# Convolutional attention, self-attention and soft expert routing over four batches

A Trainium2 kernel in Tile, and a series of changes to it. Each change is traced through the code, then its result is given.

`tile_unshifted` takes four batches through a convolutional attention layer (layer 0), a self-attention layer (layer 1) and a soft routing of tokens to experts. Keys and values of a whole sequence live in pool `seq` under tags `"k"` and `"v"`, two slots each, and blocks of 512 columns pass through the pools `blk`, `att` and `prep` and through DRAM tiles such as `e1`. `stage` steps the attention of one batch and layer and, between its steps, advances generators with side work such as `conv`, `attn_keys` or `route`; each step ends in `tc.no_sync_barrier()`, which keeps later work from being scheduled ahead of earlier work. Semaphore waits come from the tracked accesses of each tile, and a slot is handed on once every access to its tile is done.

## The inputs

The reference program's inputs, by name, type and shape:

~~~text
x: float32 [4, 128, 64, 64]
L0_conv_w1: float32 [64, 128]
L0_conv_b1: float32 [64]
L0_conv_a1: float32 []
L0_conv_w2: float32 [64, 128]
L0_conv_b2: float32 [64]
L0_conv_a2: float32 []
L0_conv_wa: float32 [128, 128]
L0_conv_ba: float32 [128]
L0_conv_aa: float32 []
L1_attn_Wq: float32 [128, 128]
L1_attn_Wk: float32 [128, 128]
L1_attn_Wv: float32 [128, 128]
L1_ffn_gate_w: float32 [64, 128]
L1_ffn_gate_b: float32 [64]
L1_ffn_weight1: float32 [64, 129, 512]
L1_ffn_weight2: float32 [64, 513, 128]
~~~

## The kernel

This version passes the check below. Parts that the changes do not touch are left out, as marked.

~~~python
from collections import deque
from contextlib import ExitStack
import concourse.bass as bass
import concourse.tile as tile
from concourse import mybir
from concourse.masks import make_identity
from concourse._compat import with_exitstack
F32 = mybir.dt.float32
AF = mybir.ActivationFunctionType
ALU = mybir.AluOpType
AX = mybir.AxisListType
PSUM = bass.MemoryType.PSUM
P = 128
BLK = 512
GN_EPS = 1e-5
LN_EPS = 1e-5
SCORE_COLS = {0: (slice(0, P),), 1: (slice(0, P // 2), slice(P // 2, P))}
@with_exitstack
def tile_unshifted(
    ctx: ExitStack, tc: tile.TileContext, a: dict, out: bass.AP, all_sum, all_inv, top_sum, top_inv
):
    nc = tc.nc
    x = a["x"]
    B, C, S = x.shape
    E, D1, H = a["weight1"].shape
    O = a["weight2"].shape[2]
    CR = a["w12T"].shape[1] // 2
    assert C == P and D1 == P + 1 and O == P and 2 * CR == P and 2 * E == P and B == 4
    NB = S // BLK
    NJ = S // P
    SUB = BLK // P
    NP = NJ // 2
    NG = NP // 2
    NHC = H // P
    GS = C // 32
    const = ctx.enter_context(tc.tile_pool(name="const", bufs=1))
    keep = ctx.enter_context(tc.tile_pool(name="keep", bufs=1))
    small = ctx.enter_context(tc.tile_pool(name="small", bufs=2))
    dram = ctx.enter_context(tc.tile_pool(name="dram", bufs=1, space=bass.MemoryType.DRAM))
    ps_sc = ctx.enter_context(tc.tile_pool(name="ps_sc", bufs=2, space=PSUM))
    ps_av = ctx.enter_context(tc.tile_pool(name="ps_av", bufs=1, space=PSUM))
    ps_ms = ctx.enter_context(tc.tile_pool(name="ps_ms", bufs=2, space=PSUM))
    seq = ctx.enter_context(tc.tile_pool(name="seq", bufs=2))
    ends = {name: ctx.enter_context(ExitStack()) for name in ("blk", "att", "prep")}
    pools = {
        name: ends[name].enter_context(tc.tile_pool(name=name, bufs=2, side=side))
        for name, side in (("blk", "left"), ("att", "right"), ("prep", "right"))
    }
    of_pool = {"q": "att", "xs": "prep", "xn": "prep", "ye": "prep", "te": "prep"}
    def sc_tile(name):
        return ps_sc.tile([P, 2, BLK], F32, tag="sc", name=name)
    def ms_tile(name):
        return ps_ms.tile([P, BLK], F32, tag="ms", name=name)
    def block_tile(tag, name, bufs=2):
        pool = pools[of_pool.get(tag, "blk")]
        return pool.tile([P, BLK], F32, tag=tag, name=name, bufs=bufs)
    def dram_tile(shape, name):
        return dram.tile(shape, F32, tag=name, name=name)
# ... lines 59 to 63 left out
    first_pair = dram_tile([P, S], "first_pair")
    e1 = [[dram_tile([CR, BLK], f"e1_{b}_{n}") for n in range(NB)] for b in range(B)]
    def load_block(tag, src, name, bufs):
        t = block_tile(tag, name, bufs)
        nc.sync.dma_start(out=t, in_=src)
        return t
    def x_of(b, n):
        return x[b][:, bass.ts(n, BLK)]
    first_x = seq.tile([P, S], F32, tag="v", name="first_x")
    for i, q in enumerate((nc.sync, nc.scalar, nc.sync, nc.scalar)):
        part = bass.ts(i, S // 4)
        q.dma_start(out=first_x[:, part], in_=x[0][:, part])
    def const_load(name, shape, src):
        t = const.tile(shape, F32, tag=name, name=name)
        nc.scalar.dma_start(out=t, in_=src)
        return t
    w12 = const_load("w12", [P, 2 * CR], a["w12T"])
    b12 = const_load("b12", [P, 1], a["b12"])
    a12 = const.tile([P, 1], F32, tag="a12", name="a12")
    for i, al in enumerate(("a1", "a2")):
        nc.scalar.dma_start(
            out=a12[i * CR : (i + 1) * CR, :], in_=a[al].partition_broadcast(CR)
        )
    wa = const_load("wa_sb", [P, C], a["waT"])
# ... lines 88 to 93 left out
    gate_b = const.tile([P, 1], F32, tag="gate_b", name="gate_b")
    w2b = const.tile([P, O], F32, tag="w2b", name="w2b")
# ... lines 96 to 99 left out
    ident = const.tile([P, P], F32, tag="ident", name="ident")
    make_identity(nc, ident)
    ones = const.tile([P, P], F32, tag="ones", name="ones")
    nc.gpsimd.memset(ones, 1.0)
    mhalf = const.tile([P, SUB], F32, tag="mhalf", name="mhalf")
    nc.gpsimd.memset(mhalf, -0.5)
    last = const.tile([P, P], F32, tag="last", name="last")
# ... lines 107 to 111 left out
    unfold = const.tile([P, P], F32, tag="unfold", name="unfold")
    nc.gpsimd.tensor_sub(unfold, ident, last)
    avg_g = const.tile([P, P], F32, tag="avg_g", name="avg_g")
# ... lines 115 to 124 left out
    def inv_sqrt(dst, var, eps, k, name):
        v = small.tile([P, SUB], F32, tag="iv", name=f"{name}_v")
        y = small.tile([P, SUB], F32, tag="iy", name=f"{name}_y")
        z = small.tile([P, SUB], F32, tag="iz", name=f"{name}_z")
        nc.vector.tensor_scalar(v[:, :k], var, eps, None, op0=ALU.add)
        nc.gpsimd.tensor_tensor(y[:, :k], v[:, :k], mhalf[:, :k], op=ALU.pow)
        nc.vector.tensor_mul(z[:, :k], y[:, :k], y[:, :k])
        nc.vector.tensor_mul(z[:, :k], z[:, :k], v[:, :k])
        nc.vector.tensor_scalar(z[:, :k], z[:, :k], -0.5, 1.5, op0=ALU.mult, op1=ALU.add)
        nc.vector.tensor_mul(dst, y[:, :k], z[:, :k])
    gn = {}
    def group_norm(b, first=None):
        st = small.tile([P, NB, 6], F32, tag="gn_st", name=f"gn_st{b}")
        def pair(i):
            if i == NB // 2:
                return []
            if first is not None:
                return [first[:, bass.ts(2 * i + h, BLK)] for h in range(2)]
            return [
                load_block("xs", x_of(b, 2 * i + h), f"g{b}_{2 * i + h}", 4) for h in range(2)
            ]
        coming = pair(0)
        yield
        for i in range(NB // 2):
            blocks, coming = coming, pair(i + 1)
            for h in range(2):
                nc.vector.bn_stats(out=st[:, 2 * i + h, :], in_=blocks[h])
            yield
        mv = small.tile([P, 2], F32, tag="gn_mv", name=f"gn_mv{b}")
        nc.vector.bn_aggr(out=mv, in_=st.rearrange("p n s -> p (n s)"))
        yield
        pm = ms_tile(f"gn_pm{b}")
        nc.tensor.matmul(pm[:, 0:1], lhsT=avg_g, rhs=mv[:, 0:1], start=True, stop=True)
        ab = const.tile([P, 2], F32, tag=f"gn{b}", name=f"gn{b}")
        nc.vector.tensor_copy(ab[:, 0:1], pm[:, 0:1])
        d = small.tile([P, 2], F32, tag="gn_d", name=f"gn_d{b}")
        nc.vector.tensor_sub(d[:, 0:1], mv[:, 0:1], ab[:, 0:1])
        nc.vector.scalar_tensor_tensor(
            d[:, 1:2], in0=d[:, 0:1], scalar=d[:, 0:1], in1=mv[:, 1:2], op0=ALU.mult, op1=ALU.add
        )
        yield
        pv = ms_tile(f"gn_pv{b}")
        nc.tensor.matmul(pv[:, 0:1], lhsT=avg_g, rhs=d[:, 1:2], start=True, stop=True)
        inv_sqrt(ab[:, 1:2], pv[:, 0:1], GN_EPS, 1, f"gn{b}")
        gn[b] = ab
        yield
    def prelu(outs, y, t, alpha):
        nc.vector.tensor_scalar(t, y, 0.0, alpha, op0=ALU.min, op1=ALU.mult)
        for o, part in outs:
            nc.vector.scalar_tensor_tensor(
                o, in0=part(y), scalar=0.0, in1=part(t), op0=ALU.max, op1=ALU.add
            )
    def normed(b, xb, name):
        xn = block_tile("xn", name)
        nc.vector.tensor_scalar(
            xn, xb, gn[b][:, 0:1], gn[b][:, 1:2], op0=ALU.subtract, op1=ALU.mult
        )
        return xn
    keys, values, queries, resid = {}, {}, {}, {}
    def spread_query(b, n, src):
        queries[b, 0, n] = q = block_tile("q", f"e1_{b}_{n}")
        for h in range(2):
            nc.sync.dma_start(out=q[h * CR : (h + 1) * CR, :], in_=src)
    def conv(b, whole=None):
        kA = seq.tile([P, NP, P], F32, tag="k", name=f"e2_{b}")
        vT = seq.tile([P, NJ, C], F32, tag="v", name=f"asm{b}")
        keys[b, 0], values[b, 0] = kA, vT
        def block(n):
            if whole is None:
                return load_block("xs", x_of(b, n), f"ck{b}_{n}", 4)
            return whole[:, bass.ts(n, BLK)]
        xb = block(0)
        for n in range(NB):
            xn = normed(b, xb, f"xk{b}_{n}")
            if n + 1 < NB:
                xb = block(n + 1)
            yield
            pe = ms_tile(f"pe{b}_{n}")
            nc.tensor.matmul(pe, lhsT=w12, rhs=xn, start=True, stop=True)
            y, t = block_tile("ye", f"ye{b}_{n}"), block_tile("te", f"te{b}_{n}")
            nc.scalar.activation(y, pe, AF.Identity, bias=b12)
            prelu([(y, lambda z: z)], y, t, a12)
            y4 = y[CR:, :].rearrange("c (p h t) -> c p h t", h=2, t=P)
            for h in range(2):
                nc.sync.dma_start(
                    out=kA[h * CR : (h + 1) * CR, bass.ts(n, SUB // 2), :], in_=y4[:, :, h, :]
                )
            if whole is not None and n == 0:
                spread_query(b, n, y[:CR, :])
            else:
                nc.sync.dma_start(out=e1[b][n], in_=y[:CR, :])
            yield
            pa = ms_tile(f"pa{b}_{n}")
            for s in range(SUB):
                nc.tensor.matmul(
                    pa[:, bass.ts(s, P)], lhsT=xn[:, bass.ts(s, P)], rhs=wa, start=True, stop=True
                )
            y2, t2 = block_tile("ye", f"ya{b}_{n}"), block_tile("te", f"ta{b}_{n}")
            y3 = y2.rearrange("p (s c) -> p s c", c=C)
            nc.vector.tensor_tensor(
                y3, pa.rearrange("p (s c) -> p s c", c=C),
                ba.unsqueeze(1).to_broadcast([P, SUB, C]), op=ALU.add,
            )
            prelu(
                [(vT[:, bass.ts(n, SUB), :], lambda z: z.rearrange("p (s c) -> p s c", c=C))],
                y2, t2, aa,
            )
            yield
    def conv_query(b, n):
        resid[b, 0, n] = load_block("xq", x_of(b, n), f"xq{b}_{n}", 4)
        if (b, 0, n) not in queries:
            spread_query(b, n, e1[b][n])
        yield
    SQ = 32
    def turn(src, t):
        nc.vector.transpose(t, src)
        for q in range(P // SQ):
            yield q, t[bass.ts(q, SQ), :].rearrange("i (s t j) -> i s t j", s=SUB, j=SQ)
    def turn_to_tokens(src, t, dst):
        d = dst.rearrange("(t i) s c -> i s t c", i=SQ)
        for q, part in turn(src, t):
            nc.sync.dma_start(out=d[:, :, :, bass.ts(q, SQ)], in_=part)
    def turn_to_channels(src, t, dst):
        d = dst.rearrange("(t i) (s q j) -> i s t q j", i=SQ, s=SUB, j=SQ)
        for q, part in turn(src, t):
            nc.sync.dma_start(out=d[:, :, :, q, :], in_=part)
    def norm_tokens(src, dst, name):
        nch = dst.shape[2]
        st = small.tile([P, SUB, 6], F32, tag="ln_st", name=f"{name}_st")
        mv = small.tile([P, SUB, 2], F32, tag="ln_mv", name=f"{name}_mv")
        rs = small.tile([P, SUB], F32, tag="ln_rs", name=f"{name}_rs")
        for s in range(SUB):
            nc.vector.bn_stats(out=st[:, s, :], in_=src[:, s, :])
        for s in range(SUB):
            nc.vector.bn_aggr(out=mv[:, s, :], in_=st[:, s, :])
        inv_sqrt(rs, mv[:, :, 1], LN_EPS, SUB, name)
        for s in range(SUB):
            nc.vector.tensor_scalar(
                dst[:, s, :], src[:, s, :nch], mv[:, s, 0:1], rs[:, s : s + 1],
                op0=ALU.subtract, op1=ALU.mult,
            )
    def to_channels(src, dst, name):
        pt = ms_tile(f"{name}_c")
        for s in range(SUB):
            nc.tensor.transpose(pt[:, bass.ts(s, P)], src[:, s, :], ident)
        nc.scalar.copy(dst, pt)
    def attn_keys(b):
        kA = seq.tile([P, S], F32, tag="k", name=f"t{b}")
        vT = seq.tile([P, NJ, C], F32, tag="v", name=f"tt{b}")
        keys[b, 1], values[b, 1] = kA, vT
        nc.gpsimd.memset(vT[:, :, C - 1 : C], 1.0)
        def load_keys(n):
            nc.sync.dma_start(out=kA[:, bass.ts(n, BLK)], in_=t1[b][n])
        def load_tokens_of(n):
            return load_block("xs", x1T[b][n].rearrange("p s c -> p (s c)"), f"ak{b}_{n}", 4)
        xb = load_tokens_of(0)
        for n in range(NB):
            yield
            norm_tokens(
                xb.rearrange("p (s c) -> p s c", c=C), vT[:, bass.ts(n, SUB), : C - 1],
                f"l1_{b}_{n}",
            )
            if n + 1 < NB:
                xb = load_tokens_of(n + 1)
            yield
            turn_to_channels(
                vT[:, bass.ts(n, SUB), :].rearrange("p s c -> p (s c)"),
                block_tile("te", f"kt{b}_{n}"), t1[b][n],
            )
            yield
# ... lines 295 to 298 left out
    HC = C // 2
    mixed = {}
    def mix_values(b):
        vT = values[b, 1]
        mixed[b] = st = seq.tile([P, NP, 3, HC], F32, tag="mixed", name=f"mixed{b}", bufs=1)
        v4 = vT.rearrange("p (j h) c -> p j h c", h=2)
        for n in range(NB):
            ps = bass.ts(n, SUB // 2)
            a11, a21 = v4[:, ps, 0, :HC], v4[:, ps, 0, HC:]
            a12, a22 = v4[:, ps, 1, :HC], v4[:, ps, 1, HC:]
            s1, s2, s3 = (st[:, ps, i, :] for i in range(3))
            nc.gpsimd.tensor_add(s1, a21, a22)
            nc.gpsimd.tensor_sub(s2, s1, a11)
# ... lines 312 to 314 left out
    wqk = const.tile([P, P], F32, tag="wqk", name="wqk")
    wvd = const.tile([P, C + 1], F32, tag="wvd", name="wvd")
    def weights_qk():
        wT = []
        for nm, w in (("q", wqT), ("k", wkT)):
            pw = ms_tile(f"pw{nm}")
            nc.tensor.matmul(pw[:, :P], lhsT=w, rhs=unfold, start=True, stop=True)
            t = block_tile("te", f"w{nm}")[:, :P]
            nc.vector.tensor_copy(t, pw[:, :P])
            wT.append(t)
# ... lines 325 to 334 left out
    def attn_query(b, n):
        resid[b, 1, n] = load_block("xq", x1T[b][n].rearrange("p s c -> p (s c)"), f"xr{b}_{n}", 4)
        yield
        yield
        pq = ms_tile(f"pq{b}_{n}")
        for part in SCORE_COLS[1]:
            nc.tensor.matmul(
                pq[part, :], lhsT=wqk[:, part], rhs=keys[b, 1][:, bass.ts(n, BLK)],
                start=True, stop=True,
            )
        q = block_tile("q", f"q{b}_{n}")
        nc.scalar.copy(q, pq)
        queries[b, 1, n] = q
        yield
    avs, sums = {}, {}
    before = []
    def products():
        if not before:
            return
        b, layer, n, g, pts = before.pop()
        if g == 0:
            avs[b, layer, n] = ps_av.tile([P, 2, BLK], F32, tag="av", name=f"av{b}_{layer}_{n}")
        (rows_products if layer == 0 else mixed_products)(b, n, g, pts)
        if g == NG - 1:
            after.append(finish(b, layer, n))
    def rows_products(b, n, g, pts):
        for i, pt in enumerate(pts):
            for h in range(2):
                j = 2 * (2 * g + i) + h
                for r in range(2):
                    rows = bass.ts(r, CR)
                    nc.tensor.matmul(
                        avs[b, 0, n][:, r, :], lhsT=values[b, 0][rows, j, :], rhs=pt[rows, h, :],
                        start=(j == 0), stop=(j == NJ - 1),
                    )
    HB = BLK // 2
    def mix(pt, name):
        tt = pools["att"].tile([P, 2, BLK], F32, tag="sx", name=name, bufs=4).rearrange(
            "p h (q t) -> p (h q) t", q=2
        )
        p4 = pt.rearrange("p h (q t) -> p h q t", q=2)
        nc.vector.tensor_sub(tt[:, 0:2, :], p4[:, :, 1, :], p4[:, 0, :, :])
        nc.vector.tensor_add(p4[:, 0, 1, :], tt[:, 1, :], p4[:, 0, 0, :])
        nc.vector.tensor_sub(tt[:, 2, :], p4[:, 1, 0, :], p4[:, 0, 1, :])
        return p4, tt
    def mixed_products(b, n, g, pts):
        av = avs[b, 1, n].rearrange("p k (s t) -> p k s t", s=2)
        v, st = values[b, 1], mixed[b]
        def mm(half, bank, slot, lhsT, rhs, first, final):
            nc.tensor.matmul(
                av[bass.ts(half, HC), bank, slot, :], lhsT=lhsT, rhs=rhs, start=first, stop=final,
                skip_group_check=True,
            )
# ... lines 388 to 400 left out
    def attention(b, layer):
# ... lines 402 to 404 left out
        for n in range(NB):
            q = queries[b, layer, n]
            for g in range(NG):
# ... lines 408 to 423 left out
                for i, ps in enumerate(pss):
                    pt = pools["att"].tile(
# ... lines 426 to 435 left out
                elif g == 0:
                    sums[b, n] = pools["att"].tile(
# ... lines 438 to 446 left out
    def finish(b, layer, n):
        return (finish_conv if layer == 0 else finish_attn)(b, n)
    def finish_conv(b, n):
# ... lines 450 to 460 left out
        nc.tensor.matmul(pd, lhsT=ones, rhs=c1, start=True, stop=True)
        r = block_tile("inv", f"inv{nm}")
        nc.vector.reciprocal(r, pd)
        nc.gpsimd.tensor_mul(u, u, r)
        nc.gpsimd.tensor_add(all_inv, all_inv, r)
        xp = block_tile("xp", f"xp{nm}")
        nc.gpsimd.tensor_add(xp, resid.pop((b, 0, n)), u)
        yield
        turn_to_tokens(xp, block_tile("tb", f"xt{nm}"), x1T[b][n])
    def finish_attn(b, n):
        nm = f"{b}_1_{n}"
        av = avs.pop((b, 1, n))
        u, c0, c1 = (block_tile(t, f"{t}{nm}") for t in ("u", "c0", "c1"))
        sw = block_tile("sw", f"sw{nm}", 1)
        lo, hi = slice(0, HC), slice(HC, C)
        nc.scalar.copy(c0, av[:, 0, :])
# ... lines 477 to 486 left out
        yield
        xq = resid.pop((b, 1, n)).rearrange("p (s c) -> p s c", c=C)
        xT = block_tile("inv", f"xT{nm}").rearrange("p (s c) -> p s c", c=C)
        for k, (s0, ns) in enumerate(((0, 3), (3, 1))):
            pv = ms_tile(f"pv{nm}_{k}")[:, : ns * (C + 1)].rearrange("p (s c) -> p s c", c=C + 1)
# ... lines 492 to 508 left out
        tb = pools["blk"].tile([P, SUB, C], F32, tag="tb", name=f"tb{nm}")
        tg = block_tile("c1", f"tg{nm}")
        if b == B - 1 and n == NB - 1:
            norm_tokens(xT, tb, f"l2_{b}_{n}")
            nc.sync.dma_start(out=tokens[b][n], in_=tb)
            xp = block_tile("xp", f"xp{nm}")
            to_channels(xT, xp, f"x2_{b}_{n}")
            nc.sync.dma_start(out=x2[b][n], in_=xp)
            yield
            to_channels(tb, tg, f"l2_{b}_{n}")
        else:
            turn_to_channels(
                xT.rearrange("p s c -> p (s c)"), block_tile("xp", f"xt{nm}"), x2[b][n]
            )
            yield
            norm_tokens(xT, tb, f"l2_{b}_{n}")
            nc.sync.dma_start(out=tokens[b][n], in_=tb)
            turn_to_channels(
                tb.rearrange("p s c -> p (s c)"), block_tile("c0", f"tt{nm}"), t2[b][n]
            )
            yield
            yield
            nc.sync.dma_start(out=tg, in_=t2[b][n])
            yield
        yield
        if n == 0:
            if b % 2 == 0:
                M[b // 2] = keep.tile([P, S], F32, tag="M", name=f"M{b // 2}")
            cand[b] = small.tile([P, NB, 8], F32, tag="cand", name=f"cand{b}")
# ... lines 538 to 551 left out
    PAD = 32
    pooled = keep.tile([P, E, B], F32, tag="pooled", name="pooled")
    twin = const.tile([P, 2, E], F32, tag="twin", name="twin")
    for h in range(2):
        nc.gpsimd.tensor_add(twin[:, h, :], ident[:, :E], ident[:, E:])
    inv_tot = keep.tile([P, B // 2], F32, tag="inv_tot", name="inv_tot")
    def load_tokens(b, tok, n):
        nc.sync.dma_start(out=tok[:, bass.ts(n, SUB), :], in_=tokens[b][n])
    def route(b, take):
        hs = slice((b % 2) * E, (b % 2 + 1) * E)
        m = M[b // 2][hs, :]
        neg = small.tile([P, 1], F32, tag="r_neg", name=f"r_neg{b}")
        tot = small.tile([P, 4], F32, tag="r_tot", name=f"r_tot{b}")
        top = small.tile([P, 8], F32, tag="r_top", name=f"r_top{b}")
        nc.vector.max(out=top[hs, :], in_=cand[b][hs].rearrange("p n k -> p (n k)"))
        nc.vector.tensor_scalar(neg[hs, :], top[hs, 0:1], -1.0, None, op0=ALU.mult)
        z = take("z")[hs, :]
        nc.vector.match_replace(
            out=z, in_to_replace=top[hs, :], in_values=m, imm_value=-3.0e38
        )
        yield
        own = take("e")
        ex = m if own is None else own[hs, :]
        quarter = [bass.ts(i, S // 4) for i in range(4)]
        for i, part in enumerate(quarter):
# ... lines 577 to 581 left out
        inv = inv_tot[hs, b // 2 : b // 2 + 1]
        nc.vector.tensor_reduce(tot[hs, 0:1], tot[hs, :], axis=AX.X, op=ALU.add)
        nc.vector.reciprocal(inv, tot[hs, 0:1])
        subtract = nc.vector.tensor_sub if b == B - 1 else nc.gpsimd.tensor_sub
        for i, part in enumerate(quarter):
            nc.scalar.activation(z[:, part], z[:, part], AF.Exp, bias=neg[hs, :])
# ... lines 588 to 590 left out
        tok = take("tok")
        for n in range(NB - 1 if b == B - 1 else 0, NB):
            load_tokens(b, tok, n)
# ... lines 594 to 597 left out
        inv2 = small.tile([P, 1], F32, tag="r_inv2", name=f"inv2_{b}")
        nc.vector.tensor_copy(inv2, p2[:, 0:1])
        mT = take("mT")
        per = BLK // E
        def pool_tokens(pp, js):
            for j in js:
                nc.tensor.matmul(
                    pp[bass.ts(j % 2, E), :C], lhsT=mT[:, j, :], rhs=tok[:, j, :],
                    start=(j < 2), stop=(j >= NJ - 2),
                )
# ... lines 608 to 617 left out
        if b == 1:
            nc.sync.dma_start(out=first_pair, in_=M[0])
        halves = take("halves")[:, :C]
        nc.vector.tensor_scalar(halves, pp[:, :C], inv2, None, op0=ALU.mult)
        yield
        pq = ms_tile(f"pool{b}")
# ... lines 624 to 626 left out
    def run(gen):
        for _ in gen:
            pass
    def step_after():
        while after:
            try:
                next(after[0])
                return
            except StopIteration:
                after.popleft()
    def idle(k):
        for _ in range(k):
            yield
    def done_after(gen):
        yield from idle(NG + 1)
        yield from gen
    def chain(*gens):
        for g in gens:
            yield from g
    def query(b, layer, n):
        return conv_query(b, n) if layer == 0 else attn_query(b, n)
    def stage(b, layer, beside, then, ahead=None, pace=(6, 3)):
        coming = iter(())
        for k in range(pace[0]):
            next(ahead or iter(()), None)
        for n, g in attention(b, layer):
            step_after()
            if g == 1:
                coming = query(b, layer, n + 1) if n + 1 < NB else then and query(*then, 0)
                coming = coming or iter(())
            next(coming, None)
            if n == 0 and ahead:
                for _ in range(pace[1]):
                    next(ahead, None)
            else:
                next(beside, None)
            tc.no_sync_barrier()
        run(coming)
        run(beside)
    run(group_norm(0, first_x))
# ... lines 667 to 670 left out
    tc.no_sync_barrier()
    def take_from_seq(b):
        def take(what):
            if what == "e":
                return None
            if what == "halves":
                return block_tile("c0", f"{what}{b}")
            shape, tag = {
                "z": ([P, S], "k"), "tok": ([P, NJ, C], "k"), "mT": ([P, NJ, E], "v")
            }[what]
            return seq.tile(shape, F32, tag=tag, name=f"{what}{b}")
        return take
    EG = 4
    W = {}
    def weights(g, pool, tag):
        e0 = g * EG
        W[g] = w = pool.tile([P, 2, EG * H], F32, tag=tag, name=f"w{g}")
        nc.sync.dma_start(
            out=w[:, 0, :].rearrange("d (e h) -> d e h", e=EG),
            in_=a["weight1"][e0 : e0 + EG, 0 : D1 - 1, :].rearrange("e d h -> d e h"),
        )
        nc.sync.dma_start(
            out=w[:, 1, :].rearrange("p (e c o) -> p e c o", e=EG, c=NHC),
            in_=a["weight2"][e0 : e0 + EG, 0:H, :].rearrange("e (p c) o -> p e c o", c=NHC),
        )
    def first_weights():
        yield from idle(2)
        weights(0, seq, "k")
        yield from idle(4)
        weights(1, seq, "v")
        yield
# ... lines 702 to 708 left out
    ends["prep"].close()
    stage(3, 1, chain(done_after(route(2, take_from_seq(2))), first_weights()), None,
          ahead=mix_values(3), pace=(2, 1))
    products()
    ends["att"].close()
    ring = ctx.enter_context(tc.tile_pool(name="ring", bufs=4, side="right", reuse_waits="tile"))
    w1b = seq.tile([E, H], F32, tag="mixed", name="w1b", bufs=1)
    nc.sync.dma_start(out=w1b, in_=a["weight1"][:, D1 - 1, :])
    last_tok = seq.tile([P, NJ, C], F32, tag="v", name=f"tok{B - 1}")
    for n in range(NB - 1):
        load_tokens(B - 1, last_tok, n)
    for g in range(2, 6):
        weights(g, ring, "w")
# ... lines 722 to 724 left out
    late = ctx.enter_context(tc.tile_pool(name="late", bufs=1, reuse_waits="tile"))
    w1bT = late.tile([P, NHC, E], F32, tag="w1bT", name="w1bT")
# ... lines 727 to 732 left out
    pooledT = late.tile([P, E, PAD], F32, tag="pooledT", name="pooledT")
    nc.gpsimd.memset(pooledT, 0.0)
    def take_late(what):
        if what == "tok":
            return last_tok
        shape, pool, tag = {
            "z": ([P, S], late, "z"), "e": ([P, S], seq, "k"), "mT": ([P, NJ, E], seq, "mixed"),
            "halves": ([P, H], late, "hp"),
        }[what]
        return pool.tile(
            shape, F32, tag=tag, name=f"{what}{B - 1}", bufs=2 if tag in ("k", "v", "hp") else 1
        )
    run(route(B - 1, take_late))
# ... lines 746 to 751 left out
    outT = late.tile([P, B, E], F32, tag="outT", name="outT")
    osb = seq.tile([P, E // EG, O], F32, tag="mixed", name="osb", bufs=1)
    half_g = E // EG // 2
    pht = ps_av.tile([P, 2, BLK], F32, tag="av", name="pht")
    hps, hTs, pos = {}, {}, {}
    def first_product(g):
        ph = ms_tile(f"ph{g}")
        for j in range(EG):
            nc.tensor.matmul(
                ph[bass.ts(j, PAD), :], lhsT=pooledT[:, g * EG + j, :],
                rhs=W[g][:, 0, bass.ts(j, H)], start=True, stop=True,
            )
        hps[g] = hp = late.tile([P, H], F32, tag="hp", name=f"hp{g}", bufs=2)
        nc.vector.tensor_copy(hp, ph)
    def hidden(g):
        pt, hp = pht[:, g % 2, :], hps.pop(g)
        for c in range(NHC):
            nc.tensor.transpose(
                pt[:, bass.ts(c, P)], hp.rearrange("p (q c) -> p c q", c=NHC)[:, c, :], ident
            )
        hTs[g] = hT = late.tile([P, NHC, EG, PAD], F32, tag="hT", name=f"hT{g}", bufs=2)
        nc.vector.tensor_tensor(
            hT, pt.rearrange("p (c j b) -> p c j b", c=NHC, j=EG),
            w1bT[:, :, bass.ts(g, EG)].unsqueeze(3).to_broadcast([P, NHC, EG, PAD]), op=ALU.add,
        )
        nc.scalar.activation(hT, hT, AF.Gelu)
# ... lines 778 to 808 left out
    M[0] = seq.tile([P, S], F32, tag="k", name="M0b")
    nc.sync.dma_start(out=M[0], in_=first_pair)
    ys = []
    for i in range(B // 2):
        for q in range(2):
            pool, tag = ((seq, "k"), (seq, "v"), (seq, "v"), (late, "z"))[2 * i + q]
            y = pool.tile([P, NB // 2, 2, BLK], F32, tag=tag, name=f"y{i}_{q}")
# ... lines 816 to 819 left out
    for i in range(B // 2):
# ... lines 821 to 824 left out
        oe = small.tile([P, O], F32, tag="oe", name=f"oe{i}")
# ... lines 826 to 840 left out
def tile_general(ctx: ExitStack, tc: tile.TileContext, a: dict, out: bass.AP):
    nc = tc.nc
    x = a["x"]
    B, C, S = x.shape
    E, D1, H = a["weight1"].shape
    O = a["weight2"].shape[2]
    CR = a["w12T"].shape[1] // 2
    assert C == P and D1 == P + 1 and O == P and 2 * CR == P and 2 * E == P
    NB = S // BLK
    NJ = S // P
    SUB = BLK // P
    NP = NJ // 2
    NHC = H // P
    const = ctx.enter_context(tc.tile_pool(name="const", bufs=1))
    keep = ctx.enter_context(tc.tile_pool(name="keep", bufs=1))
    tmp = ctx.enter_context(tc.tile_pool(name="tmp", bufs=2))
    small = ctx.enter_context(tc.tile_pool(name="small", bufs=2))
    ps_sc = ctx.enter_context(tc.tile_pool(name="ps_sc", bufs=2, space=PSUM))
    ps_av = ctx.enter_context(tc.tile_pool(name="ps_av", bufs=2, space=PSUM))
    ps_ms = ctx.enter_context(tc.tile_pool(name="ps_ms", bufs=2, space=PSUM))
    def sc_tile(name):
        return ps_sc.tile([P, 2, BLK], F32, tag="sc", name=name)
    def ms_tile(name):
        return ps_ms.tile([P, BLK], F32, tag="ms", name=name)
    X = []
    for b in range(B):
        t = keep.tile([P, S], F32, tag=f"x{b}", name=f"x{b}")
# ... lines 868 to 871 left out
    def const_load(name, shape, src):
        t = const.tile(shape, F32, tag=name, name=name)
        nc.scalar.dma_start(out=t, in_=src)
        return t
# ... lines 876 to 883 left out
    a12 = const.tile([P, 1], F32, tag="a12", name="a12")
    gate = const.tile([P, 2, E], F32, tag="gate", name="gate")
    gate_b = const.tile([P, 1], F32, tag="gate_b", name="gate_b")
    w2b = const.tile([P, O], F32, tag="w2b", name="w2b")
# ... lines 888 to 896 left out
    ident = const.tile([P, P], F32, tag="ident", name="ident")
    make_identity(nc, ident)
    ones = const.tile([P, P], F32, tag="ones", name="ones")
    nc.gpsimd.memset(ones, 1.0)
    avg_c = const.tile([P, P], F32, tag="avg_c", name="avg_c")
    nc.gpsimd.memset(avg_c, 1.0 / C)
    eps = const.tile([P, 1], F32, tag="eps", name="eps")
    nc.gpsimd.memset(eps, LN_EPS)
    gn_eps = const.tile([P, 1], F32, tag="gn_eps", name="gn_eps")
    nc.gpsimd.memset(gn_eps, GN_EPS)
    G = 32
    GS = C // G
    avg_g = const.tile([P, P], F32, tag="avg_g", name="avg_g")
# ... lines 910 to 919 left out
    w1bT = const.tile([P, E, NHC], F32, tag="w1bT", name="w1bT")
# ... lines 921 to 926 left out
    M = [keep.tile([P, S], F32, tag=f"m{i}", name=f"m{i}") for i in range((B + 1) // 2)]
    pooledT = keep.tile([P, E, B], F32, tag="pooledT", name="pooledT")
    def group_norm(b):
        st = small.tile([P, NB, 6], F32, tag="gn_st", name=f"gn_st{b}")
        for n in range(NB):
            nc.vector.bn_stats(out=st[:, n, :], in_=X[b][:, bass.ts(n, BLK)])
        mv = small.tile([P, 2], F32, tag="gn_mv", name=f"gn_mv{b}")
        nc.vector.bn_aggr(out=mv, in_=st.rearrange("p n s -> p (n s)"))
        pm = ms_tile(f"gn_pm{b}")
        nc.tensor.matmul(pm[:, 0:1], lhsT=avg_g, rhs=mv[:, 0:1], start=True, stop=True)
        ab = const.tile([P, 2], F32, tag=f"gn{b}", name=f"gn{b}")
        nc.vector.tensor_copy(ab[:, 0:1], pm[:, 0:1])
        d = small.tile([P, 2], F32, tag="gn_d", name=f"gn_d{b}")
        nc.vector.tensor_sub(d[:, 0:1], mv[:, 0:1], ab[:, 0:1])
        nc.vector.scalar_tensor_tensor(
            d[:, 1:2], in0=d[:, 0:1], scalar=d[:, 0:1], in1=mv[:, 1:2], op0=ALU.mult, op1=ALU.add
        )
        pv = ms_tile(f"gn_pv{b}")
        nc.tensor.matmul(pv[:, 0:1], lhsT=avg_g, rhs=d[:, 1:2], start=True, stop=True)
        sd = small.tile([P, 1], F32, tag="gn_sd", name=f"gn_sd{b}")
        nc.scalar.activation(sd, pv[:, 0:1], AF.Sqrt, bias=gn_eps)
        nc.vector.reciprocal(ab[:, 1:2], sd)
        return ab
    def layer_norm(b, n, name):
# ... lines 951 to 953 left out
        xc = tmp.tile([P, BLK], F32, tag="xc", name=f"{name}_xc")
        nc.vector.tensor_sub(xc, xb, pm)
        sq = tmp.tile([P, BLK], F32, tag="sq", name=f"{name}_sq")
# ... lines 957 to 959 left out
        sd = tmp.tile([P, BLK], F32, tag="sd", name=f"{name}_sd")
# ... lines 961 to 964 left out
    def attention(b, layer, qA, kA, vT, K, scale, row):
# ... lines 966 to 968 left out
        def max_unit(n, u):
            ic, jb = divmod(u, NP // SUB)
            if u == 0:
                mx[n] = small.tile([P, SUB, NP // SUB], F32, tag="mx", name=f"mx{nm}_{n}")
# ... lines 973 to 981 left out
        def shift(n):
            neg = small.tile([P, SUB], F32, tag="neg", name=f"neg{nm}_{n}")
            nc.vector.tensor_reduce(neg, mx[n], axis=AX.X, op=ALU.max, negate=True)
            pb = ms_tile(f"pb{nm}_{n}")
            for ic in range(SUB):
                dg = small.tile([P, P], F32, tag="dg", name=f"dg{nm}_{n}_{ic}")
# ... lines 988 to 991 left out
            else:
                shifts[n] = tmp.tile([P, BLK], F32, tag="mb", name=f"mb{nm}_{n}")
                nc.scalar.copy(shifts[n], pb)
        def prob_unit(n, p):
# ... lines 996 to 1003 left out
            pt = tmp.tile([P, 2, BLK], F32, tag="pt", name=f"pt{nm}_{n}_{p}", bufs=3)
# ... lines 1005 to 1011 left out
            if p == 1:
                sums[n] = tmp.tile([P, 2, BLK], F32, tag="sacc", name=f"sacc{nm}_{n}")
# ... lines 1014 to 1016 left out
        def av_unit(n, p):
            if p == 0:
                avs[n] = ps_av.tile([P, BLK], F32, tag="av", name=f"av{nm}_{n}")
            for h in range(2):
                nc.tensor.matmul(
                    avs[n], lhsT=vT[:, 2 * p + h, :], rhs=pts[n, p][:, h, :],
                    start=(p == 0 and h == 0), stop=(p == NP - 1 and h == 1),
                )
        def finish(n):
            pd = ms_tile(f"pd{nm}_{n}")
            for h in range(2):
                nc.tensor.matmul(pd, lhsT=ones, rhs=sums[n][:, h, :], start=(h == 0), stop=(h == 1))
            r = tmp.tile([P, BLK], F32, tag="fin", name=f"fin{nm}_{n}")
            nc.vector.reciprocal(r, pd)
            nc.vector.tensor_mul(r, avs[n], r)
            xb = X[b][:, bass.ts(n, BLK)]
            nc.vector.tensor_add(xb, xb, r)
# ... lines 1034 to 1047 left out
    def prelu(outs, y, t, alpha):
        nc.vector.tensor_scalar(t, y, 0.0, alpha, op0=ALU.min, op1=ALU.mult)
        for o, part in outs:
            nc.vector.scalar_tensor_tensor(
                o, in0=part(y), scalar=0.0, in1=part(t), op0=ALU.max, op1=ALU.add
            )
    def conv_projections(b, gn, qA, kA, vT):
        nc.vector.memset(kA[CR : CR + 1, :], 1.0)
        for n in range(NB):
            cols = bass.ts(n, BLK)
            xn = tmp.tile([P, BLK], F32, tag="xc", name=f"xn{b}_{n}")
# ... lines 1059 to 1063 left out
            y = tmp.tile([P, BLK], F32, tag="sd", name=f"ye{b}_{n}")
            t = tmp.tile([P, BLK], F32, tag="sq", name=f"te{b}_{n}")
# ... lines 1066 to 1075 left out
            y2 = tmp.tile([P, SUB, C], F32, tag="sd", name=f"ya{b}_{n}")
            t2 = tmp.tile([P, SUB, C], F32, tag="sq", name=f"ta{b}_{n}")
# ... lines 1078 to 1082 left out
    def attn_projections(b, qA, kA, vT):
        for n in range(NB):
# ... lines 1085 to 1091 left out
            pv = ps_av.tile([P, BLK], F32, tag="av", name=f"pv{b}_{n}")
# ... lines 1093 to 1099 left out
    def route(b, zt, mT, tok):
        hs = slice((b % 2) * E, (b % 2 + 1) * E)
        m = M[b // 2][hs, :]
        for n in range(NB):
            cols = bass.ts(n, BLK)
            t = layer_norm(b, n, f"ln2_{b}_{n}")
            pg = ps_av.tile([P, BLK], F32, tag="av", name=f"pg{b}_{n}")
# ... lines 1107 to 1114 left out
        neg = small.tile([P, 1], F32, tag="r_neg", name=f"r_neg{b}")
        tot = small.tile([P, 1], F32, tag="r_tot", name=f"r_tot{b}")
        top = small.tile([P, 8], F32, tag="r_top", name=f"r_top{b}")
# ... lines 1118 to 1133 left out
        pp = ps_av.tile([P, BLK], F32, tag="av", name=f"pp{b}")
# ... lines 1135 to 1140 left out
    with tc.tile_pool(name="seq", bufs=1) as seq:
        def seq_tile(tag, name):
            return seq.tile([P, S], F32, tag=tag, name=name)
# ... lines 1144 to 1158 left out
    EG = 4
    outT = keep.tile([P, B, E], F32, tag="outT", name="outT")
    with tc.tile_pool(name="wts", bufs=3) as wts:
        po = ps_av.tile([P, E * B], F32, tag="av", name="po")
        for g in range(E // EG):
            e0 = g * EG
            w1 = wts.tile([P, EG, H], F32, tag="w1", name=f"w1_{g}")
# ... lines 1166 to 1168 left out
            w2 = wts.tile([P, EG, NHC, O], F32, tag="w2", name=f"w2_{g}")
# ... lines 1170 to 1184 left out
            hb = small.tile([P, EG * NHC, B], F32, tag="hb", name=f"hb{g}")
            bias = w1bT[:, e0 : e0 + EG, :].rearrange("p e h -> p (e h)").unsqueeze(2)
            nc.vector.tensor_tensor(hb, ph4, bias.to_broadcast([P, EG * NHC, B]), op=ALU.add)
            hT = small.tile([P, EG * NHC, B], F32, tag="hT", name=f"hT{g}")
# ... lines 1189 to 1200 left out
        for i in range((B + 1) // 2):
# ... lines 1202 to 1205 left out
            oe = small.tile([P, O], F32, tag="oe", name=f"oe{i}")
            nc.vector.tensor_add(oe, pe[:, :O], w2b)
            for h in range(2):
                b = 2 * i + h
                hs = slice(h * E, (h + 1) * E)
                for n in range(0, NB, 2):
# ... lines 1212 to 1218 left out
                    y = tmp.tile([P, 2 * BLK], F32, tag="pt", name=f"y{b}_{n}", bufs=3)
                    nc.vector.tensor_add(y, X[b][:, cols], px.rearrange("p k c -> p (k c)"))
                    nc.sync.dma_start(out=out[b][:, cols], in_=y)
SAFE_SUM = 1e30
SAFE_INV = 1e25
SAFE_RATIO = 256.0
@with_exitstack
def tile_conv_attn_hybrid(ctx: ExitStack, tc: tile.TileContext, a: dict, out: bass.AP):
    nc = tc.nc
    guard = ctx.enter_context(tc.tile_pool(name="guard", bufs=1))
    all_sum = guard.tile([P, BLK], F32, tag="all_sum", name="all_sum")
    all_inv = guard.tile([P, BLK], F32, tag="all_inv", name="all_inv")
    nc.gpsimd.memset(all_sum, 0.0)
    nc.gpsimd.memset(all_inv, 0.0)
    top_sum = guard.tile([P, P], F32, tag="top_sum", name="top_sum")
    top_inv = guard.tile([P, P], F32, tag="top_inv", name="top_inv")
# ... lines 1235 to 1237 left out
    ok = guard.tile([P, 4], F32, tag="ok", name="ok")
# ... lines 1239 to 1248 left out
    both = guard.tile([P, 1], F32, tag="both", name="both")
# ... lines 1250 to 1252 left out
    ones = guard.tile([P, 1], F32, tag="ones_g", name="ones_g")
    nc.gpsimd.memset(ones, 1.0)
    count = guard.tile([1, 1], mybir.dt.int32, tag="count", name="count")
    with tc.tile_pool(name="ps_g", bufs=1, space=PSUM) as ps_g:
        pc = ps_g.tile([1, 1], F32, tag="pc", name="pc")
# ... lines 1258 to 1262 left out
def kernel(**inputs):
# ... lines 1264 to 1287 left out
    for name, v in laid.items():
        v = np.ascontiguousarray(v)
        arrays[f"in_{name}_dram"] = v
        args[name] = nc.dram_tensor(
            f"in_{name}_dram", v.shape, mybir.dt.from_np(v.dtype), kind="ExternalInput"
        ).ap()
    out = nc.dram_tensor("out_dram", (n, c, h * w), F32, kind="ExternalOutput").ap()
# ... lines 1295 to 1299 left out
~~~

## The check

Each version is built for the chip and then run in the instruction-level simulator with its race detector on. The run must end, and the outputs must be finite and agree with the reference within bounds. A version can fail by a data race (a PSUM bank conflict among them), a semaphore race, a deadlock, NaN or inf, wrong values, a read of memory that it has not written, or a refusal by the build. The simulator fills memory that was never written with NaN and refuses most reads of bytes that still belong to an earlier tile. Tile gives a tile its slot at its first write; tiles of one tag take their slots in the order in which the code first writes them, while other ready work may be reordered; a deadlock over slots is found when the kernel is built.

## Change 1, to the kernel above

~~~diff
--- before.py
+++ after.py
@@ -209,10 +209,7 @@
                 nc.sync.dma_start(
                     out=kA[h * CR : (h + 1) * CR, bass.ts(n, SUB // 2), :], in_=y4[:, :, h, :]
                 )
-            if whole is not None and n == 0:
-                spread_query(b, n, y[:CR, :])
-            else:
-                nc.sync.dma_start(out=e1[b][n], in_=y[:CR, :])
+            nc.sync.dma_start(out=e1[b][n], in_=y[:CR, :])
             yield
             pa = ms_tile(f"pa{b}_{n}")
             for s in range(SUB):
~~~

The change makes conv store every query block to e1, the first included, so that conv_query always fills q from e1. Two things are to be checked: whether e1[0][0] is written before conv_query(0, 0) reads it, and whether queries[0, 0, 0] is set, with its q tile filled, before attention(0, 0) uses it.

In `conv` the line `nc.sync.dma_start(out=e1[b][n], in_=y[:CR, :])` now runs for all NB blocks, ahead of the second of the block's three yields. The start-up code calls `next(first_conv)` three times and then `run(query(0, 0, 0))`, so block 0's store is traced before `conv_query(0, 0)` reads `e1[0][0]`. Both DMAs are issued on the sync queue, and the Trainium skill's page "DMA: Bandwidth & Descriptors" states that a shared queue does not order them. The tile does: `e1[0][0]` belongs to pool `dram`, its accesses are tracked, and the load waits for the store's completion.

The diff takes the call of `spread_query` out of `conv` and leaves the one in `conv_query`, under `if (b, 0, n) not in queries:`. That call binds `queries[0, 0, 0]` and issues two DMAs of 64 by 512 elements, into rows 0 to 63 and 64 to 127, so all 128 rows of `q` are filled. `attention(0, 0)` fetches it afterwards with `q = queries[b, layer, n]`, and its reads wait for both DMAs. Tag `"q"` has two slots and this is its first tile, so it gets one at once.

Verdict: it passes the check.

Result: the version passed the check.

## Change 2, to the kernel above

~~~diff
--- before.py
+++ after.py
@@ -579,6 +579,9 @@
             )
             if i % 2 == 1:
                 yield
+        tok = take("tok")
+        for n in range(NB - 1 if b == B - 1 else 0, NB):
+            load_tokens(b, tok, n)
         inv = inv_tot[hs, b // 2 : b // 2 + 1]
         nc.vector.tensor_reduce(tot[hs, 0:1], tot[hs, :], axis=AX.X, op=ALU.add)
         nc.vector.reciprocal(inv, tot[hs, 0:1])
~~~

The change adds to route an earlier take("tok") with its token loads, ahead of the second exponential pass, and keeps the later one. Two things are to be checked: whether the earlier tok can get a slot of tag "k" without waiting on uses of z that come after a tc.no_sync_barrier(), and whether pool_tokens reads a tok whose blocks are all loaded.

`take_from_seq` gives both `z` and `tok` tag `"k"` of pool `seq`, which is opened with `bufs=2`. While batch 0 is routed beside a stage, as `route(2, take_from_seq(2))` is beside `stage(3, 1, ...)`, one slot holds `z0` and the other the keys that the stage's attention reads step after step. The new `tok0` is first written by `nc.sync.dma_start(out=tok[:, bass.ts(n, SUB), :], in_=tokens[b][n])`, traced before the second exponential pass. It needs a third slot where there are two.

`z0` is released after its last access, which is in quarter 3 of that pass. The pass yields after quarter 1, and `stage` then calls `tc.no_sync_barrier()`, so quarters 2 and 3 lie behind a barrier, as do the further reads of those keys. The load of `tok0` waits for a slot, the slot waits for work behind the barrier, and the barrier waits for the load. The circle is closed.

The kept `tok = take("tok")` rebinds the name and loads NB blocks for batches 0 to 2, so `pool_tokens` would read a complete tile. The build stops before that matters.

Verdict: it deadlocks.

Result: the version deadlocked.

~~~text
DeadlockException: Deadlock detected!
Tile tok0_7909 (needed by I-7910, InstDMACopy from kernel.py::559) is waiting for a slot of tag 'k' of pool 'seq' (bufs=2); all of that tag's slots are held by e2_2_4682, z0_7834.
If the tiles on a line above must be live at the same time, raise bufs= for their tag or give some of them another tag.
  line 1298, in kernel: with tile.TileContext(nc) as tc:
~~~

## Change 3, on top of change 1

~~~diff
--- before.py
+++ after.py
@@ -135,21 +135,14 @@
     gn = {}
     def group_norm(b, first=None):
         st = small.tile([P, NB, 6], F32, tag="gn_st", name=f"gn_st{b}")
-        def pair(i):
-            if i == NB // 2:
-                return []
-            if first is not None:
-                return [first[:, bass.ts(2 * i + h, BLK)] for h in range(2)]
-            return [
-                load_block("xs", x_of(b, 2 * i + h), f"g{b}_{2 * i + h}", 4) for h in range(2)
-            ]
-        coming = pair(0)
-        yield
-        for i in range(NB // 2):
-            blocks, coming = coming, pair(i + 1)
-            for h in range(2):
-                nc.vector.bn_stats(out=st[:, 2 * i + h, :], in_=blocks[h])
-            yield
+        for n in range(NB):
+            if first is None:
+                xb = load_block("xs", x_of(b, n), f"g{b}_{n}", 4)
+            else:
+                xb = first[:, bass.ts(n, BLK)]
+            nc.vector.bn_stats(out=st[:, n, :], in_=xb)
+            if n % 2 == 1:
+                yield
         mv = small.tile([P, 2], F32, tag="gn_mv", name=f"gn_mv{b}")
         nc.vector.bn_aggr(out=mv, in_=st.rearrange("p n s -> p (n s)"))
         yield
@@ -180,11 +173,7 @@
             xn, xb, gn[b][:, 0:1], gn[b][:, 1:2], op0=ALU.subtract, op1=ALU.mult
         )
         return xn
-    keys, values, queries, resid = {}, {}, {}, {}
-    def spread_query(b, n, src):
-        queries[b, 0, n] = q = block_tile("q", f"e1_{b}_{n}")
-        for h in range(2):
-            nc.sync.dma_start(out=q[h * CR : (h + 1) * CR, :], in_=src)
+    keys, values = {}, {}
     def conv(b, whole=None):
         kA = seq.tile([P, NP, P], F32, tag="k", name=f"e2_{b}")
         vT = seq.tile([P, NJ, C], F32, tag="v", name=f"asm{b}")
@@ -227,10 +216,12 @@
                 y2, t2, aa,
             )
             yield
+    queries, resid = {}, {}
     def conv_query(b, n):
         resid[b, 0, n] = load_block("xq", x_of(b, n), f"xq{b}_{n}", 4)
-        if (b, 0, n) not in queries:
-            spread_query(b, n, e1[b][n])
+        queries[b, 0, n] = q = block_tile("q", f"e1_{b}_{n}")
+        for h in range(2):
+            nc.sync.dma_start(out=q[h * CR : (h + 1) * CR, :], in_=e1[b][n])
         yield
     SQ = 32
     def turn(src, t):
@@ -576,6 +567,9 @@
             )
             if i % 2 == 1:
                 yield
+        tok = take("tok")
+        for n in range(NB - 1 if b == B - 1 else 0, NB):
+            load_tokens(b, tok, n)
         inv = inv_tot[hs, b // 2 : b // 2 + 1]
         nc.vector.tensor_reduce(tot[hs, 0:1], tot[hs, :], axis=AX.X, op=ALU.add)
         nc.vector.reciprocal(inv, tot[hs, 0:1])
@@ -665,7 +659,6 @@
     for _ in range(3):
         next(first_conv)
     run(query(0, 0, 0))
-    tc.no_sync_barrier()
     def take_from_seq(b):
         def take(what):
             if what == "e":
~~~

The change makes group_norm load each block just before its bn_stats, inlines spread_query, adds an earlier take("tok") with loads to route, and drops one tc.no_sync_barrier(). Two things are to be checked: whether conv_query(0, 0) still reads e1[0][0] after its store without that barrier, and whether the added tok can get its "k" slot while z and the attention keys are live.

`conv` stores block 0 with `nc.sync.dma_start(out=e1[b][n], in_=y[:CR, :])`, and `next(first_conv)` has run three times when `run(query(0, 0, 0))` traces the read. `e1[0][0]` is a tile of pool `dram`, so the read is tracked as dependent on the store and waits for its completion. The removed `tc.no_sync_barrier()` stood after both, so this place holds.

In `route`, `z` and the added `tok` are tiles of tag `"k"` in `seq`, with `bufs=2`. For batch 0 the slots are held by `z0` and by the keys of the attention that the route runs beside. The loads of `tok0` are traced ahead of `nc.scalar.activation(z[:, part], z[:, part], AF.Exp, bias=neg[hs, :])`, with no slot free.

That second pass covers four quarters and yields after quarter 1. `stage` still ends each step in `tc.no_sync_barrier()`, so quarters 2 and 3 and the further key reads come behind one. `tok0` waits for `z0`, `z0` for quarter 3, quarter 3 for the barrier, and the barrier for the load of `tok0`: a deadlock.

Verdict: it deadlocks.

Result: the version deadlocked.

~~~text
DeadlockException: Deadlock detected!
Tile tok0_7909 (needed by I-7910, InstDMACopy from kernel.py::547) is waiting for a slot of tag 'k' of pool 'seq' (bufs=2); all of that tag's slots are held by e2_2_4631, z0_7834.
If the tiles on a line above must be live at the same time, raise bufs= for their tag or give some of them another tag.
  line 1285, in kernel: with tile.TileContext(nc) as tc:
~~~

## Change 4, to the kernel above

~~~diff
--- before.py
+++ after.py
@@ -230,10 +230,12 @@
                 y2, t2, aa,
             )
             yield
+    queries, resid = {}, {}
     def conv_query(b, n):
         resid[b, 0, n] = load_block("xq", x_of(b, n), f"xq{b}_{n}", 4)
-        if (b, 0, n) not in queries:
-            spread_query(b, n, e1[b][n])
+        queries[b, 0, n] = q = block_tile("q", f"e1_{b}_{n}")
+        for h in range(2):
+            nc.sync.dma_start(out=q[h * CR : (h + 1) * CR, :], in_=e1[b][n])
         yield
     SQ = 32
     def turn(src, t):
~~~

The change makes conv_query always allocate q and load it from e1, and binds queries and resid anew before it, leaving conv as it was. Two things are to be checked: whether spread_query and attention use the same queries dictionary after the second binding, and whether every e1[b][n] that conv_query reads, e1[0][0] included, has been written by conv.

`queries, resid = {}, {}` stands in the same function body as the first binding, so it rebinds the same variables. `spread_query`, `conv_query` and `attention` look `queries` up when they run, after both bindings, and all see the second dictionary. This place holds.

`conv` still has `if whole is not None and n == 0:`. For batch 0, which is worked from the resident `first_x`, block 0 goes through `spread_query(b, n, y[:CR, :])` into a `q` tile, and only the `else` branch stores to `e1[b][n]`. Batch 0 therefore writes NB - 1 of its NB DRAM blocks, and `e1[0][0]` receives nothing.

`conv_query(0, 0)` no longer tests for an existing entry. It replaces `queries[0, 0, 0]` by a new `q` tile and issues two DMAs with `in_=e1[b][n]`, both from `e1[0][0]`. That DRAM tile has 64 by 512, or 32768, elements, every one still the simulator's NaN, and the first load meets them. On a chip the queries of that block would be whatever bytes the DRAM held.

Verdict: it produces NaN or inf.

Result: the version produced NaN or inf.

~~~text
NonfiniteError: e1_0_0_259 has 32768 nan elements, 100%
~~~

## Change 5, on top of change 1

~~~diff
--- before.py
+++ after.py
@@ -135,21 +135,14 @@
     gn = {}
     def group_norm(b, first=None):
         st = small.tile([P, NB, 6], F32, tag="gn_st", name=f"gn_st{b}")
-        def pair(i):
-            if i == NB // 2:
-                return []
-            if first is not None:
-                return [first[:, bass.ts(2 * i + h, BLK)] for h in range(2)]
-            return [
-                load_block("xs", x_of(b, 2 * i + h), f"g{b}_{2 * i + h}", 4) for h in range(2)
-            ]
-        coming = pair(0)
-        yield
-        for i in range(NB // 2):
-            blocks, coming = coming, pair(i + 1)
-            for h in range(2):
-                nc.vector.bn_stats(out=st[:, 2 * i + h, :], in_=blocks[h])
-            yield
+        for n in range(NB):
+            if first is None:
+                xb = load_block("xs", x_of(b, n), f"g{b}_{n}", 4)
+            else:
+                xb = first[:, bass.ts(n, BLK)]
+            nc.vector.bn_stats(out=st[:, n, :], in_=xb)
+            if n % 2 == 1:
+                yield
         mv = small.tile([P, 2], F32, tag="gn_mv", name=f"gn_mv{b}")
         nc.vector.bn_aggr(out=mv, in_=st.rearrange("p n s -> p (n s)"))
         yield
@@ -180,11 +173,7 @@
             xn, xb, gn[b][:, 0:1], gn[b][:, 1:2], op0=ALU.subtract, op1=ALU.mult
         )
         return xn
-    keys, values, queries, resid = {}, {}, {}, {}
-    def spread_query(b, n, src):
-        queries[b, 0, n] = q = block_tile("q", f"e1_{b}_{n}")
-        for h in range(2):
-            nc.sync.dma_start(out=q[h * CR : (h + 1) * CR, :], in_=src)
+    keys, values = {}, {}
     def conv(b, whole=None):
         kA = seq.tile([P, NP, P], F32, tag="k", name=f"e2_{b}")
         vT = seq.tile([P, NJ, C], F32, tag="v", name=f"asm{b}")
@@ -227,10 +216,12 @@
                 y2, t2, aa,
             )
             yield
+    queries, resid = {}, {}
     def conv_query(b, n):
         resid[b, 0, n] = load_block("xq", x_of(b, n), f"xq{b}_{n}", 4)
-        if (b, 0, n) not in queries:
-            spread_query(b, n, e1[b][n])
+        queries[b, 0, n] = q = block_tile("q", f"e1_{b}_{n}")
+        for h in range(2):
+            nc.sync.dma_start(out=q[h * CR : (h + 1) * CR, :], in_=e1[b][n])
         yield
     SQ = 32
     def turn(src, t):
@@ -576,6 +567,9 @@
             )
             if i % 2 == 1:
                 yield
+        tok = take("tok")
+        for n in range(NB - 1 if b == B - 1 else 0, NB):
+            load_tokens(b, tok, n)
         inv = inv_tot[hs, b // 2 : b // 2 + 1]
         nc.vector.tensor_reduce(tot[hs, 0:1], tot[hs, :], axis=AX.X, op=ALU.add)
         nc.vector.reciprocal(inv, tot[hs, 0:1])
@@ -585,9 +579,6 @@
             subtract(m[:, part], ex[:, part], z[:, part])
             if i % 2 == 1:
                 yield
-        tok = take("tok")
-        for n in range(NB - 1 if b == B - 1 else 0, NB):
-            load_tokens(b, tok, n)
         p2 = ms_tile(f"inv2_{b}")
         nc.tensor.matmul(
             p2[:, 0:1], lhsT=twin[hs].rearrange("p h e -> p (h e)"), rhs=inv, start=True, stop=True
@@ -665,7 +656,6 @@
     for _ in range(3):
         next(first_conv)
     run(query(0, 0, 0))
-    tc.no_sync_barrier()
     def take_from_seq(b):
         def take(what):
             if what == "e":
~~~

The change moves route's take("tok") and token loads ahead of the second exponential pass, loads group_norm's blocks one at a time, inlines spread_query, and drops one tc.no_sync_barrier(). Two things are to be checked: whether tok's "k" slot can come free without work queued behind a later barrier, and whether each xs block in group_norm keeps its slot until bn_stats has read it.

`tok = take("tok")` and its loads now stand before the second exponential pass. For batch 0 `take_from_seq` places both `z` and `tok` under tag `"k"` of `seq`, with `bufs=2`. One slot holds `z0`, the other the keys of the attention this route runs beside, so the first load of `tok0` finds 0 of 2 slots free.

After those loads come `nc.scalar.activation(z[:, part], z[:, part], AF.Exp, bias=neg[hs, :])` and `subtract(m[:, part], ex[:, part], z[:, part])` for four quarters, with a `yield` after quarter 1. At that yield `stage` calls `tc.no_sync_barrier()`. Quarters 2 and 3 and the remaining reads of those keys are behind it. The load needs `z0` released, the release needs quarter 3, quarter 3 needs the barrier passed, and the barrier needs the load scheduled. Nothing can move.

In `group_norm` tag `"xs"` has 4 slots, and `nc.vector.bn_stats(out=st[:, n, :], in_=xb)` follows each load. A slot is released only after every access to its tile, so each block survives until it is read. That place holds; the `"k"` deadlock ends the build.

Verdict: it deadlocks.

Result: the version deadlocked.

~~~text
DeadlockException: Deadlock detected!
Tile tok0_7909 (needed by I-7910, InstDMACopy from kernel.py::547) is waiting for a slot of tag 'k' of pool 'seq' (bufs=2); all of that tag's slots are held by e2_2_4631, z0_7834.
If the tiles on a line above must be live at the same time, raise bufs= for their tag or give some of them another tag.
  line 1282, in kernel: with tile.TileContext(nc) as tc:
~~~
